# A change to a kernel

A Trainium2 kernel in raw Bass. Each change is traced through the code before it is run; then its result is given, and at the end why.

## The inputs

From the reference program:

~~~python
kernel_name = 'mk_xattn_ffn_d4_seqx_r8_470f25'
~~~

The reference program's inputs, by name, type and shape:

~~~text
x: float32 [4, 512, 128]
ctx_1024: float32 [4, 77, 128]
mask_Bx1xSxS2_ik0: int32 [4, 1, 512, 77]
mask_Bx1xS2_bk0: bool [4, 1, 77]
mask_BxSxS2_ik1: int32 [4, 512, 77]
L0_xattn_Wq: float32 [16, 128, 8]
L0_xattn_Wk: float32 [16, 128, 8]
L0_xattn_Wv: float32 [16, 128, 8]
L0_xattn_out_w: float32 [128, 128]
L0_xattn_out_b: float32 [128]
L0_xattn_coupling: float32 [16]
L0_ffn_fast_b: float32 [16, 16]
L0_ffn_w_fc: float32 [512, 128]
L0_ffn_w_proj: float32 [128, 512]
L0_ffn_u: float32 [512, 16]
L0_ffn_v: float32 [16, 128]
L0_ffn_gate: float32 []
L1_xattn_Wq: float32 [1024, 128]
L1_xattn_Wk: float32 [1024, 128]
L1_xattn_Wv: float32 [1024, 128]
L1_xattn_Wo: float32 [128, 1024]
L1_xattn_bo: float32 [128]
L1_ffn_We: float32 [8, 128, 128]
L1_ffn_be: float32 [8, 128]
L1_ffn_Wg: float32 [128, 8]
L1_ffn_bg: float32 [8]
L2_xattn_Wq: float32 [128, 128]
L2_xattn_Wk: float32 [128, 128]
L2_xattn_Wv: float32 [128, 128]
L2_xattn_Wp: float32 [128, 128]
L2_xattn_bp: float32 [128]
L2_ffn_ln_g: float32 [128]
L2_ffn_ln_b: float32 [128]
L2_ffn_attn_w: float32 [128, 128]
L2_ffn_attn_b: float32 [128]
L2_ffn_gate_w: float32 [128, 8]
L2_ffn_w1: float32 [8, 128, 512]
L2_ffn_b1: float32 [8, 512]
L2_ffn_w2: float32 [8, 512, 128]
L2_ffn_b2: float32 [8, 128]
L2_ffn_next_w: float32 [128, 128]
L2_ffn_next_b: float32 [128]
L3_xattn_wq: float32 [128, 128]
L3_xattn_wk: float32 [128, 128]
L3_xattn_wv: float32 [128, 128]
L3_xattn_w_out: float32 [128, 128]
L3_ffn_attn_nw: float32 [128]
L3_ffn_attn_nb: float32 [128]
L3_ffn_wg: float32 [128, 8]
L3_ffn_inter_w: float32 [8, 128, 512]
L3_ffn_inter_b: float32 [8, 512]
L3_ffn_output_w: float32 [8, 512, 128]
L3_ffn_output_b: float32 [8, 128]
L3_ffn_res_inter_w: float32 [128, 512]
L3_ffn_res_inter_b: float32 [512]
L3_ffn_res_output_w: float32 [512, 128]
L3_ffn_res_output_b: float32 [128]
L3_ffn_res_coef: float32 [128, 2]
~~~

## The kernel

This version passes the check below. Parts that the changes do not touch are left out, as marked.

~~~python
import math
from contextlib import ExitStack
import numpy as np
import concourse.bass as bass
from concourse import mybir
F32 = mybir.dt.float32
BF16 = mybir.dt.bfloat16
I32 = mybir.dt.int32
U32 = mybir.dt.uint32
U8 = mybir.dt.uint8
ALU = mybir.AluOpType
ACT = mybir.ActivationFunctionType
AX = mybir.AxisListType
P = 128
NB = 4
NT = 4
NTOK = NB * NT * P
CK = 77
# ... lines 19 to 27 left out
H16 = 16
BANK_HEADS = [(0, 6), (6, 12), (12, 16)]
ROWS16 = H16 * CK
CHUNKS16 = [(s, min(P, ROWS16 - s)) for s in range(0, ROWS16, P)]
CHUNKS2 = [(0, CK), (CK, CK)]
def head_pieces(chunks):
# ... lines 34 to 39 stand in the diff
    def __init__(self, nc, ctx, name, credit=0):
        self.sem = ctx.enter_context(nc.semaphore(name))
        self.credit = credit
        self.total = credit
        self.base = {}
    def plan(self, phase, per, reps=1):
        self.base[phase] = (self.total, per)
        self.total += per * reps
    def after(self, phase, j=0, b=0):
        base, per = self.base[phase]
        return b * per + (base + j + 1)
class Bank:
    def __init__(self, nc, ctx, name):
        self.t = ctx.enter_context(nc.psum_tensor(name, [P, 512], F32))
        self.full = Event(nc, ctx, name + "_full")
        self.drained = Event(nc, ctx, name + "_drained", credit=1)
    def plan(self, phase, per, reps=1):
        self.full.plan(phase, per, reps)
        self.drained.plan(phase, per, reps)
    def wait_empty(self, pe, phase, j=0, b=0):
        pe.wait_ge(self.drained.sem, self.drained.after(phase, j - 1, b))
    def wait_full(self, eng, phase, j=0, b=0):
        eng.wait_ge(self.full.sem, self.full.after(phase, j, b))
    def wait_drained(self, eng, phase, j=0, b=0):
        eng.wait_ge(self.drained.sem, self.drained.after(phase, j, b))
def spread(ap, axis, n):
    v = ap.unsqueeze(axis)
    shape = list(v.shape)
    shape[axis] = n
    return v.broadcast_to(shape)
STOP = 8
def four_layers(nc, a, out):
    ctx = ExitStack()
    with ctx:
        def sb(name, shape, dt=F32):
            return ctx.enter_context(nc.sbuf_tensor(name, shape, dt))
        def event(name, credit=0):
            return Event(nc, ctx, name, credit)
        S = [Bank(nc, ctx, f"scores{i}") for i in range(3)]
        TB = [Bank(nc, ctx, f"probsT{i}") for i in range(2)]
        O = Bank(nc, ctx, "mixed")
        X = Bank(nc, ctx, "transposed")
        Y = Bank(nc, ctx, "result")
# ... lines 83 to 95 left out
        probT = sb("probT", [P, 10 * P])
        mx = sb("mx", [P, 2, H16])
        rden = sb("rden", [P, 2, H16])
        mix = sb("mix", [P, NT, P])
        mixT = sb("mixT", [P, NT * P])
        hT = sb("hT", [P, NC, 512])
        ident = sb("ident", [P, P])
# ... lines 103 to 109 stand in the diff
        keysT = ctxT[:, :, PAD:PAD + CK]
# ... lines 111 to 117 stand in the diff
        mask3 = sb("mask3", [P, NB * NT, CK], BF16)
        mask_raw = sb("mask_raw", [P, NB * NT, CK], I32)
        src_raw = sb("src_raw", [P, NB, CK], U8)
        src_bias = sb("src_bias", [P, NB, CK], BF16)
        causal = sb("causal", [P, CK])
        w0 = sb("w0", [P, 4, P])
        w3 = sb("w3", [P, 4, P])
        w2 = sb("w2", [P, 4, P])
        wT = sb("wT", [P, 3, P])
        out_wT = sb("out_wT", [P, 2, P])
        rows = sb("rows", [1, 6, P])
        head_bias = sb("head_bias", [P, H16])
# ... lines 130 to 155 left out
        ph = sb("ph", [H16, 24])
        phw = sb("phw", [H16, H16 + 2])
        dg = sb("dg", [H16, H16])
        ones16 = sb("ones16", [H16, P])
# ... lines 160 to 187 left out
        res_w1 = w0[:, :, :].rearrange("p c d -> p (c d)")
# ... lines 189 to 196 left out
        w1oT = big[:, 1, 0:1024].rearrange("p (c d) -> p c d", c=8)
        head_mat = big[:, 1, 1024:3072].rearrange("p (q c d) -> p q c d", q=2, c=8)
        loaded = {}
# ... lines 200 to 205 stand in the diff
        pool_passed = event("pool_passed")
        mv_ready = event("mv_ready")
        ve_ready = event("ve_ready")
# ... lines 209 to 216 left out
        dve_prep = event("dve_prep")
# ... lines 218 to 240 left out
        loads = {n: 0 for n in loaded}
        def load(eng, group, dst, src, **kw):
            loads[group] += 16
            eng.dma_start(dst, src, **kw).then_inc(loaded[group].sem, 16)
# ... lines 245 to 281 left out
        def ln_stats_dve(dve, L, b, j=0):
            if j == 0:
                p = prev_of(L, b)
                if p is None:
                    dve.wait_ge(loaded["x"].sem, 16)
# ... lines 287 to 294 left out
            dve.sem_inc(passed.sem, 1)
# ... lines 296 to 298 left out
        def ln_rstd_pool(pool, L, b, j=0):
            eps = eps12 if (L == "L3f" and j == 1) else eps5
            pool.wait_ge(mv_ready.sem, mv_ready.after(L, j, b))
            pool.tensor_tensor(ve[:, :], mv[:, :, 1], eps[:, :], ALU.add).then_inc(ve_ready.sem, 1)
            pool.wait_ge(ve_ready.sem, ve_ready.after(L, j, b))
            pool.tensor_tensor(rstd[:, :], ve[:, :], minus_half[:, :], ALU.pow).then_inc(rstd_ready.sem, 1)
        def ln_apply_dve(dve, L, b, j=0):
# ... lines 306 to 337 left out
        def front_act(act, L, b, free=None):
# ... lines 339 to 341 left out
            act.activation(xnT[:, :], X.t[:, :], ACT.Copy).then_inc(X.drained.sem, 1)
        def scores_pe(pe, L, b, t, banks=(0, 1, 2)):
# ... lines 344 to 347 left out
            if c["H"] == 16:
                for j in banks:
                    h0, h1 = BANK_HEADS[j]
# ... lines 351 to 365 left out
        def shift_dve(dve, L, b, t):
            c = ATT[L]
            k = 3 if c["bias"] else 1
            H = c["H"]
# ... lines 370 to 378 left out
            if c["bias"]:
                dve.tensor_tensor(m, m, head_bias[:, :], ALU.add).then_inc(max_ready.sem, 1)
                dve.wait_ge(max_ready.sem, max_ready.after(L, k * t + 1, 0) + b * (k * NT))
                dve.tensor_tensor(m, m, head_bias[:, :], ALU.subtract).then_inc(max_ready.sem, 1)
                dve.wait_ge(max_ready.sem, max_ready.after(L, k * t + 2, 0) + b * (k * NT))
            for bk, h0, h1 in parts:
                dve.tensor_tensor(prob[:, t, h0 * CK:h1 * CK].rearrange("p (h k) -> p h k", k=CK),
                                  bk.t[:, 0:(h1 - h0) * CK].rearrange("p (h k) -> p h k", k=CK),
                                  spread(m[:, h0:h1], 2, CK), ALU.subtract).then_inc(bk.drained.sem, 1)
        def exp_act(act, L, b, t):
# ... lines 389 to 393 left out
            n = c["H"] * CK
            act.activation(prob[:, t, 0:n], prob[:, t, 0:n], ACT.Exp, scale=c["scale"]).then_inc(exp_ready.sem, 1)
        def normalise_dve(dve, L, b, t):
            dve.wait_ge(exp_ready.sem, exp_ready.after(L, t, b))
            r = rden[:, t % 2, :]
            dve.tensor_reduce(r, prob[:, t, :].rearrange("p (h k) -> p h k", k=CK), AX.X, ALU.add)\
# ... lines 400 to 402 left out
        def normalise_pool(pool, L, b, t):
            pool.wait_ge(den_ready.sem, den_ready.after(L, 2 * t + 1, 0) + b * (2 * NT))
            v = prob[:, t, :].rearrange("p (h k) -> p h k", k=CK)
            pool.tensor_tensor(v, v, spread(rden[:, t % 2, :], 2, CK), ALU.mult).then_inc(scaled_ready.sem, 1)
        def t_units(L, t):
            if ATT[L]["H"] == 16:
                return [(TB[0], 2 * t, 0, 4), (TB[1], t, 4, 8), (TB[0], 2 * t + 1, 8, 10)]
            return [(TB[t % 2], t // 2, 0, 2)]
        def transposes_pe(pe, L, b, t, units):
            c = ATT[L]
            chunks = CHUNKS16 if c["H"] == 16 else CHUNKS2
            if 0 not in units:
                pass
            elif c["fold"]:
# ... lines 417 to 419 left out
            for k in units:
                bk, u, c0, c1 = t_units(L, t)[k]
                bk.wait_empty(pe, L, u, b)
                for i in range(c0, c1):
                    s, n = chunks[i]
                    last = pe.transpose(bk.t[0:n, (i - c0) * P:(i - c0 + 1) * P], prob[:, t, s:s + n], ident[:, :])
                last.then_inc(bk.full.sem, 1)
# ... lines 427 to 433 stand in the diff
                dst.wait_empty(pe, L, u, b)
                pe.matmul(dst.t[:, 0:P], ones[0:1, :], rows[0:1, c["row"], :], start=True, stop=False)
                for bk, tu, c0, c1 in t_units(L, t):
                    bk.wait_drained(pe, L, tu, b)
                    for i in range(c0, c1):
                        n = chunks[i][1]
                        last = pe.matmul(dst.t[:, 0:P], probT[0:n, i * P:(i + 1) * P], c["V"][0:n, b, i, :],
                                         start=False, stop=i == len(chunks) - 1)
                last.then_inc(dst.full.sem, 1)
            else:
                w = c["dv"] + 1
                O.wait_empty(pe, L, t, b)
                for bk, tu, c0, c1 in t_units(L, t):
# ... lines 447 to 456 stand in the diff
        def probT_act(act, L, b, t, units=(0,)):
            c = ATT[L]
            for k in units:
                bk, u, c0, c1 = t_units(L, t)[k]
                n = P if c["H"] == 16 else CK
                bk.wait_full(act, L, u, b)
                if c1 == 10:
                    r = CHUNKS16[9][1]
                    act.activation(probT[:, c0 * P:(c0 + 1) * P], bk.t[:, 0:P], ACT.Copy)
                    act.activation(probT[0:r, (c0 + 1) * P:c1 * P], bk.t[0:r, P:2 * P], ACT.Copy)\
                        .then_inc(bk.drained.sem, 1)
                else:
                    act.activation(probT[0:n, c0 * P:c1 * P], bk.t[0:n, 0:(c1 - c0) * P], ACT.Copy)\
                        .then_inc(bk.drained.sem, 1)
        def mixed_dve(dve, L, b, t):
            c = ATT[L]
            if c["fold"]:
                bk, u = (O, Y)[t % 2], t // 2
                bk.wait_full(dve, L, u, b)
                ins = dve.tensor_tensor(x[:, b * NT + t, :], x[:, b * NT + t, :], bk.t[:, 0:P], ALU.add)
                ins.then_inc(bk.drained.sem, 1)
                return
            H, dv = c["H"], c["dv"]
            O.wait_full(dve, L, t, b)
            v = O.t[:, 0:H * (dv + 1)].rearrange("p (h e) -> p h e", e=dv + 1)
            r = rden[:, t % 2, 0:H]
            dve.reciprocal(r, v[:, :, dv]).then_inc(den_ready.sem, 1)
            dve.wait_ge(den_ready.sem, den_ready.after(L, t, 0) + b * NT)
            dve.tensor_tensor(mix[:, t, :].rearrange("p (h e) -> p h e", e=dv), v[:, :, 0:dv],
                              spread(r, 2, dv), ALU.mult).then_inc(O.drained.sem, 1)
        def tail_transposes_pe(pe, L, b):
            O.wait_drained(pe, L, NT - 1, b)
            O.wait_empty(pe, L, NT, b)
            for t in range(NT):
                last = pe.transpose(O.t[:, t * P:(t + 1) * P], mix[:, t, :], ident[:, :])
# ... lines 492 to 503 left out
        def tail_act(act, L, b):
# ... lines 505 to 507 left out
            act.activation(mixT[:, :], O.t[:, :], ACT.Copy).then_inc(O.drained.sem, 1)
        def tail_dve(dve, L, b):
            if ATT[L]["fold"]:
                dve.wait_ge(Y.drained.sem, Y.drained.after(L, 1, b))
                dve.wait_ge(O.drained.sem, O.drained.after(L, 1, b))
                dve.sem_inc(x_done.sem, 1)
# ... lines 514 to 519 left out
            dve.sem_inc(x_done.sem, 1)
        def attention_step(eng, name, L, b, t, before=None, ahead=None, front=None, stats=None, tail=None):
# ... lines 522 to 599 left out
        def run_attention(eng, name, L):
# ... lines 601 to 626 left out
            def body(b, last):
# ... lines 628 to 659 left out
                elif name == "act":
                    tail_act(eng, L, b)
                elif name == "dve":
                    tail_dve(eng, L, b)
            front(0)
            head(0, 0)
            head(0, 1)
            with eng.Fori(0, NB - 1) as b:
# ... lines 668 to 766 stand in the diff
                bk.plan(L, 2)
            S[0].plan(L, 2 + NB)
            X.plan(L, 1 + NB)
# ... lines 770 to 774 left out
        def prep1_pe(pe):
            L = "prepL1x"
            pe.wait_ge(loaded["attn1"].sem, LOADS["attn1"])
            def pairs(lhs, rhs, unit):
                for p in range(8):
                    for par, bk in enumerate(pair_banks(p)):
# ... lines 781 to 788 left out
            for i, bk in enumerate((X, Y)):
                bk.wait_empty(pe, L, 0)
                for c in range(4):
                    last = pe.transpose(bk.t[:, c * P:(c + 1) * P], w1o[:, (4 * i + c) * P:(4 * i + c + 1) * P],
                                        ident[:, :])
# ... lines 794 to 796 left out
            for h in range(H16):
                bk = (TB[1], O)[h % 2]
                bk.wait_empty(pe, L, h // 2)
                pe.matmul(bk.t[:, 0:NB * CK], head_mat[:, h % 2, h // 2, :], keysT, start=True, stop=True)\
# ... lines 801 to 816 left out
        def prep1_act(act):
            L = "prepL1x"
            def halves(unit):
                for i in range(2):
                    S[i].wait_full(act, L, unit)
                    act.activation(head_mat[:, 0, 4 * i:4 * i + 4, :], S[i].t[:, :].rearrange("p (c d) -> p c d", c=4),
                                   ACT.Copy).then_inc(S[i].drained.sem, 1)
# ... lines 824 to 834 left out
            for b in range(NB):
# ... lines 836 to 840 left out
                act.activation(V1[0:r, b, 9, :], S[0].t[0:r, P:2 * P], ACT.Copy).then_inc(S[0].drained.sem, 1)
        def prep1_dve(dve):
            L = "prepL1x"
            dve.wait_ge(loaded["mask1"].sem, LOADS["mask1"])
# ... lines 845 to 849 left out
            for b in range(NB):
                v = mask1[:, b * NT:(b + 1) * NT, :]
                dve.tensor_tensor(v, v, spread(src_bias[:, b, :], 1, NT), ALU.min).then_inc(mask_made.sem, 1)
# ... lines 853 to 871 left out
        def prep2_pe(pe):
            L = "prepL2x"
            pe.wait_ge(loaded["attn2"].sem, LOADS["attn2"])
# ... lines 875 to 882 left out
            for h, (bk, src) in enumerate(((S[0], Y), (S[1], O))):
                src.wait_drained(pe, L)
                bk.wait_empty(pe, L)
                pe.matmul(bk.t[:, 0:NB * CK], a2[:, h, :], keysT, start=True, stop=True).then_inc(bk.full.sem, 1)
# ... lines 887 to 891 left out
        def prep2_act(act):
            L = "prepL2x"
            for h, bk in enumerate((Y, O)):
                bk.wait_full(act, L)
                act.activation(a2[:, h, :], bk.t[:, 0:P], ACT.Copy).then_inc(bk.drained.sem, 1)
            X.wait_full(act, L)
            act.activation(wT[:, 0, :], X.t[:, 0:P], ACT.Copy)
            act.activation(out_wT[:, 0, :], X.t[:, P:2 * P], ACT.Copy).then_inc(X.drained.sem, 1)
# ... lines 900 to 922 left out
        def prep_ffn0_dve(dve):
            dve.wait_ge(loaded["ffn0"].sem, LOADS["ffn0"])
            n = 0
            def step(ins):
                nonlocal n
                n += 1
                ins.then_inc(tern.sem, 1)
                dve.wait_ge(tern.sem, n)
# ... lines 931 to 952 left out
            dve.tensor_scalar(bv[:, :], TB[1].t[0:16, 0:P], gate[:, 0:1], None, ALU.mult).then_inc(TB[1].drained.sem, 1)
        TERN_STEPS = 15
        def prep_ffn0_pe(pe):
            L = "prepL0f"
            pe.wait_ge(loaded["ffn0"].sem, LOADS["ffn0"])
# ... lines 958 to 978 left out
        def prep_ffn0_act(act):
            L = "prepL0f"
            TB[0].wait_full(act, L)
            act.activation(lrT[:, :], TB[0].t[0:16, :], ACT.Copy).then_inc(TB[0].drained.sem, 1)
            X.wait_full(act, L)
            act.activation(wfcT[:, :], X.t[:, :], ACT.Copy).then_inc(X.drained.sem, 1)
# ... lines 985 to 1007 left out
        def add_result_dve(dve, L, b):
# ... lines 1009 to 1012 left out
            dve.sem_inc(x_done.sem, 1)
        def run_ffn0(eng, name):
            L = "L0f"
            def squares(b):
                for c, bk in enumerate(FC_BANKS):
                    bk.wait_drained(eng, L, 0, b)
                    eng.tensor_tensor(hT[:, c, :], hT[:, c, :], hT[:, c, :], ALU.mult).then_inc(square_ready.sem, 1)
# ... lines 1020 to 1065 left out
        def run_ffn1(eng, name):
# ... lines 1067 to 1096 left out
            def gate_dve_a(b, k):
                O.wait_full(eng, L, 0, b)
                eng.tensor_tensor(lg[:, :, 0:NE], O.t[:, 0:NT * NE].rearrange("p (t e) -> p t e", t=NT),
                                  spread(bg1[:, :], 1, NT), ALU.add).then_inc(O.drained.sem, 1)
# ... lines 1101 to 1103 left out
            def gate_dve_b(b, k):
                eng.wait_ge(gate_exp.sem, gate_exp.after(L, 0, b))
                eng.sem_inc(passed.sem, 1)
# ... lines 1107 to 1109 left out
                eng.sem_inc(passed.sem, 1)
# ... lines 1111 to 1131 left out
            def combine_dve(b, t):
                xt = x[:, b * NT + t, :]
                m = 6 * t
                for i, bk in enumerate(tile_banks(t)):
                    bk.wait_full(eng, L, t // 2, b)
                    for e in range(4):
                        ins = eng.scalar_tensor_tensor(xt, bk.t[:, e * P:(e + 1) * P], gsel[:, t, 4 * i + e:4 * i + e + 1],
# ... lines 1139 to 1146 left out
            def first(b):
# ... lines 1148 to 1150 left out
                elif name == "act":
                    X.wait_full(eng, L, 0, b)
                    eng.activation(xnT[:, :], X.t[:, :], ACT.Copy).then_inc(logits_in.sem, 1)
            def body(b, last):
# ... lines 1155 to 1164 left out
                elif name == "act":
# ... lines 1166 to 1168 left out
                    eng.activation(gT[:, :], TB[0].t[0:NE, :], ACT.Copy).then_inc(TB[0].drained.sem, 1)
                    if not last:
# ... lines 1171 to 1173 left out
                        eng.activation(mixT[:, :], X.t[:, :], ACT.Copy).then_inc(X.drained.sem, 1)
# ... lines 1175 to 1191 left out
            if name in ("pe", "act"):
                first(0)
                if name == "act":
                    eng.wait_ge(gate_step.sem, gate_step.after(L, 1, 0))
                    eng.activation(ex[:, :, 0:NE], lg[:, :, 0:NE], ACT.Exp).then_inc(gate_exp.sem, 1)
                    eng.activation(mixT[:, :], X.t[:, :], ACT.Copy).then_inc(X.drained.sem, 1)
# ... lines 1198 to 1220 left out
        def run_ffn2(eng, name):
# ... lines 1222 to 1297 left out
            if name == "pe":
                eng.wait_ge(loaded["ffn2"].sem, LOADS["ffn2"])
            if name == "act":
                eng.wait_ge(loaded["ffn2"].sem, LOADS["ffn2"])
            if name == "dve":
                eng.wait_ge(loaded["ffn2"].sem, LOADS["ffn2"])
# ... lines 1304 to 1340 left out
        def run_ffn3(eng, name):
            L = "L3f"
            def front(b):
                if name == "dve":
# ... lines 1345 to 1347 left out
                    eng.tensor_tensor(x_rows(b), x_rows(b), xn[:, :, :], ALU.add).then_inc(base_added.sem, 1)
# ... lines 1349 to 1352 left out
                elif name == "pool":
# ... lines 1354 to 1357 left out
                    eng.sem_inc(pool_passed.sem, 1)
                    eng.tensor_tensor(dst, z[:, :, :], spread(nw_all, 1, NT), ALU.mult).then_inc(normed_ready.sem, 1)
                    eng.wait_ge(normed_ready.sem, normed_ready.after(L, 0, b))
                    eng.sem_inc(pool_passed.sem, 1)
                    eng.tensor_tensor(dst, dst, spread(nb_all, 1, NT), ALU.add).then_inc(normed_ready.sem, 1)
# ... lines 1363 to 1381 left out
            def gate_dve(b):
# ... lines 1383 to 1394 left out
                eng.sem_inc(passed.sem, 1)
# ... lines 1396 to 1398 left out
                eng.sem_inc(passed.sem, 1)
# ... lines 1400 to 1434 left out
            def finish(b):
                if name == "pe":
                    proj_pe(eng, L, b, res_w2, 4, activated)
                elif name == "dve":
                    Y.wait_full(eng, L, 0, b)
                    for t in range(NT):
                        xt = x[:, b * NT + t, :]
                        ins = eng.scalar_tensor_tensor(xt, Y.t[:, t * P:(t + 1) * P],
# ... lines 1443 to 1445 left out
            if name != "pool":
                eng.wait_ge(loaded["ffn3"].sem, LOADS["ffn3"])
            else:
                eng.wait_ge(loaded["ffn3"].sem, LOADS["ffn3"])
# ... lines 1450 to 1500 left out
            elif name == "act":
                for i, bk in enumerate((S[0], S[1], S[2], TB[0])):
                    bk.wait_full(eng, "sent")
                    eng.activation(sentT[:, i * 512:(i + 1) * 512], bk.t[:, :], ACT.Copy).then_inc(bk.drained.sem, 1)
# ... lines 1505 to 1512 left out
            elif name == "dve":
                n = 0
                def step(ins):
                    nonlocal n
                    n += 1
                    ins.then_inc(route_step.sem, 1)
                    eng.wait_ge(route_step.sem, n)
# ... lines 1520 to 1526 left out
                eng.tensor_tensor(weight_of, weight_of, kept, ALU.mult)
                step(eng.tensor_tensor(slot_get, slot, kept, ALU.mult))
                step(eng.tensor_scalar(kept, kept, -float(2 * NTOK), float(2 * NTOK), ALU.mult, ALU.add))
                step(eng.tensor_tensor(slot_put, slot, kept, ALU.add))
# ... lines 1531 to 1535 left out
                for b in range(NB):
                    eng.wait_ge(gathered[b].sem, 16 * NT)
                    for t in range(NT):
                        g = b * NT + t
                        last = eng.scalar_tensor_tensor(x[:, g, :], got[:, g, :], weight_of[:, g:g + 1], x[:, g, :],
                                                        ALU.mult, ALU.add)
                    last.then_inc(x_done.sem, 1)
            elif name == "pool":
# ... lines 1544 to 1555 left out
        def route_constants_pool(pool):
# ... lines 1557 to 1559 left out
            pool.affine_select(out=earlier, in_=earlier, compare_op=ALU.is_gt, fill=0.0, base=0,
                               pattern=[[1, P]], channel_multiplier=-1).then_inc(route_made.sem, 1)
            pool.memset(onesb, 1.0).then_inc(route_made.sem, 1)
# ... lines 1563 to 1569 stand in the diff
        plan_prep1()
        plan_attention("L1x")
        plan_ffn1()
        plan_prep2()
        plan_attention("L2x")
        plan_ffn2()
        plan_prep03("L3x")
# ... lines 1577 to 1597 stand in the diff
            dve.wait_ge(made.sem, MADE)
            n = 1
            def step(ins):
                nonlocal n
                n += 1
# ... lines 1603 to 1612 stand in the diff
                step(dve.tensor_scalar(ph[:, 5:6], ph[:, 4:5], ROUND, -TWO_PI, ALU.subtract, ALU.mult))
# ... lines 1614 to 1635 stand in the diff
        @block.sync
        def _(sp):
            load(sp, "x", x[:, :, :], a["x"].rearrange("b (t p) d -> p (b t) d", p=P))
            load(sp, "ctx", ctx_tok[:, :, :], a["ctx_1024"].rearrange("b k d -> k b d"))
            for i, n in enumerate(("Wq", "Wk", "Wv")):
                load(sp, "w0", w0[:, i, :].rearrange("d (h k) -> d h k", h=H16),
                     a["L0_xattn_" + n].rearrange("h d k -> d h k"))
            load(sp, "w0", w0[:, 3, :], a["L0_xattn_out_w"])
            load(sp, "w0", rows[0:1, 0, :], a["L0_xattn_out_b"].rearrange("(a n) -> a n", a=1))
            load(sp, "const", phw[:, 0:H16], a["phase_weights"])
            load(sp, "const", phw[:, 16:17], a["phase_intrinsic"])
            load(sp, "const", ph[:, 7:8], a["L0_xattn_coupling"].rearrange("(n a) -> n a", a=1))
# ... lines 1648 to 1668 left out
            for i, n in enumerate(("Wq", "Wk", "Wv", "Wp")):
# ... lines 1670 to 1721 left out
            for n in loaded:
                if loads[n]:
                    sp.wait_ge(loaded[n].sem, loads[n])
        @block.gpsimd
        def _(pool):
            for bk in BANKS:
                pool.sem_inc(bk.drained.sem, 1)
            k = [0]
            def step(ins):
                k[0] += 1
                ins.then_inc(pool_step.sem, 1)
                pool.wait_ge(pool_step.sem, k[0])
            pool.memset(ident[:, :], 0.0)
# ... lines 1735 to 1739 left out
            pool.memset(grid[:, :, :], 1.0)
            step(pool.memset(ctxT[:, :, :], 0.0))
            step(pool.affine_select(out=ident[:, :], in_=ident[:, :], compare_op=ALU.not_equal, fill=1.0, base=0,
                                    pattern=[[-1, P]], channel_multiplier=1))
            pool.tensor_copy(identb[:, :], ident[:, :])
            pool.memset(V2[:, :, :, 64], 1.0)
            step(pool.memset(causal[:, :], 0.0))
            step(pool.affine_select(out=causal[:, :], in_=causal[:, :], compare_op=ALU.is_ge, fill=-1e13, base=0,
                                    pattern=[[-1, CK]], channel_multiplier=1))
            step(pool.iota(iota8[:, :], pattern=[[1, NE]], base=0, channel_multiplier=0,
                           allow_small_or_imprecise_dtypes=True))
            step(pool.affine_select(out=blk[:, :], in_=blk[:, :], compare_op=ALU.is_ge, fill=0.0, base=0,
# ... lines 1752 to 1765 stand in the diff
            for L in LAYERS:
                if L in ATT:
                    run_attention(pool, "pool", L)
# ... lines 1769 to 1773 left out
                    run_ffn2(pool, "pool")
                if L == "L3f":
                    route_constants_pool(pool)
# ... lines 1777 to 1786 stand in the diff
                    prep2_act(act)
                if L == "L0f":
                    prep_ffn0_act(act)
# ... lines 1790 to 1795 left out
                if L == "L2f":
                    run_ffn2(act, "act")
                if L == "L3f":
# ... lines 1799 to 1808 stand in the diff
                    prep2_dve(dve)
                if L == "L0f":
                    prep_ffn0_dve(dve)
                if L == "L3x":
                    dve.wait_ge(loaded["mask3"].sem, LOADS["mask3"])
                    dve.tensor_scalar(mask3[:, :, :], mask_raw[:, :, :], 1.0, MASKED, ALU.is_equal, ALU.mult)\
                        .then_inc(mask_made.sem, 1)
                if L == "L1f":
                    dve.wait_ge(loaded["ffn1"].sem, LOADS["ffn1"])
# ... lines 1818 to 1823 left out
                if L == "L2f":
                    run_ffn2(dve, "dve")
                if L == "L3f":
# ... lines 1827 to 1836 stand in the diff
                    prep2_pe(pe)
                if L == "L0f":
                    prep_ffn0_pe(pe)
                if L == "L1x":
                    pe.wait_ge(mask_made.sem, 2 + NB)
                if L == "L3x":
                    pe.wait_ge(mask_made.sem, 3 + NB)
                if L == "L1f":
                    pe.wait_ge(loaded["ffn1"].sem, LOADS["ffn1"])
# ... lines 1846 to 1855 left out
def phase_tables():
    side = 4
    w = np.zeros((H16, H16), np.float32)
    for i in range(H16):
# ... lines 1860 to 1863 left out
    f = np.asarray([[1.0 + 0.1 * h] for h in range(H16)], np.float32)
# ... lines 1865 to 1890 left out
~~~

## The check

Each version is built for the chip and then run in the instruction-level simulator with its race detector on. The run must end, and the outputs must be finite and agree with the reference within bounds. A version can fail by a data race, a semaphore race, a deadlock, NaN or inf, wrong values, a read of memory that it has not written, or a refusal by the build. The simulator fills memory that was never written with NaN and refuses most reads of bytes that still belong to an earlier tile. The race detector takes semaphore waits and drains, with what follows from them, as order. Queue order serves between TensorE's matmuls and transposes, except in the row-tile case below; on another engine it does not order a compute instruction's write after an earlier compute instruction's read, whatever the distance. It also counts as data races, when nothing orders them, two engines on one PSUM bank and 32-partition quadrant, reads included; two matmuls from different row tiles of one tiling mode into one bank and quadrant; and two Pool instructions in which different Q7 cores both read or both write the same 16 partitions, the cores being counted from each operand's start partition. A wait on an engine's compute instruction covers its earlier compute instructions. Most reads of SBUF or PSUM bytes last written under another tensor's name are refused, padding included.

## Change 1, to the kernel above

~~~diff
--- before.py
+++ after.py
@@ -34,6 +34,7 @@
     return [(c, h) for c, (s, n) in enumerate(chunks) for h in range(s // CK, (s + n - 1) // CK + 1)]
 PIECES16 = head_pieces(CHUNKS16)
 PIECES2 = head_pieces(CHUNKS2)
+CHUNK_HEAD = [min(s // CK, H16 - 3) for s, _ in CHUNKS16]
 PAD = P
 T_UNITS = [(0, 4), (4, 8), (8, 10)]
 class Event:
@@ -103,7 +104,7 @@
         identb = sb("identb", [P, P], BF16)
         ones = sb("ones", [1, P])
         blk = sb("blk", [P, H16])
-        grid = sb("grid", [P, 10, H16])
+        grid = sb("grid", [P, 10, 3])
         ctx_all = sb("ctx_tok", [P, NB, P])
         ctx_tok = ctx_all[0:CK, :, :]
         ctxT = sb("ctxT", [P, NB, PAD + CK + PAD])
@@ -111,7 +112,7 @@
         GA = sb("GA", [P, NB, H16, CK])
         GB = sb("GB", [P, NB, H16, CK])
         G2 = sb("G2", [P, NB, 2, CK])
-        V03 = sb("V03", [P, NB, len(PIECES16), 9])
+        V03 = sb("V03", [P, NB, 10, 3, 9])
         V1 = sb("V1", [P, NB, 10, P])
         V2 = sb("V2", [P, NB, 2, 65])
         mask1 = sb("mask1", [P, NB * NT, CK], BF16)
@@ -200,6 +201,7 @@
         for n in ("x", "const", "w0", "ctx", "mask1", "mask3", "ffn0", "attn1", "ffn1", "attn2", "ffn2", "attn3", "ffn3"):
             loaded[n] = event("loaded_" + n)
         made = event("constants_made")
+        rep_made = event("repeated_keys_made")
         pool_step = event("pool_step")
         stats_ready = event("stats_ready")
         passed = event("passed")
@@ -427,7 +429,6 @@
         def mix_pe(pe, L, b, t):
             c = ATT[L]
             chunks = CHUNKS16 if c["H"] == 16 else CHUNKS2
-            pieces = PIECES16 if c["H"] == 16 else PIECES2
             first = True
             if c["fold"]:
                 dst, u = (O, Y)[t % 2], t // 2
@@ -447,10 +448,11 @@
                     bk.wait_drained(pe, L, tu, b)
                     for i in range(c0, c1):
                         n = chunks[i][1]
-                        q = [k for k, (cc, _) in enumerate(pieces) if cc == i]
-                        h0 = pieces[q[0]][1]
-                        last = pe.matmul(O.t[:, h0 * w:(h0 + len(q)) * w], probT[0:n, i * P:(i + 1) * P],
-                                         c["V"][0:n, b, q[0]:q[0] + len(q), :],
+                        if c["H"] == 16:
+                            h0, nh, v = CHUNK_HEAD[i], 3, c["V"][0:n, b, i, :, :]
+                        else:
+                            h0, nh, v = i, 1, c["V"][0:n, b, i, :]
+                        last = pe.matmul(O.t[:, h0 * w:(h0 + nh) * w], probT[0:n, i * P:(i + 1) * P], v,
                                          start=first, stop=i == len(chunks) - 1, skip_group_check=True)
                         first = False
                 last.then_inc(O.full.sem, 1)
@@ -668,99 +670,108 @@
                 body(b, False)
             body(NB - 1, True)
         WINDOW = lambda b, c, h, n: ctxT[:, b, PAD + P * c - CK * h:PAD + P * c - CK * h + n]
+        PREP03_PARTS = 9
+        repT = probT[:, 0:NB * 3 * CK].rearrange("p (b r k) -> p b (r k)", b=NB, r=3)
         def plan_prep03(L):
-            X.plan("prep" + L, 2)
-            O.plan("prep" + L, 1)
+            X.plan("prep" + L, 1)
+            if L == "L0x":
+                O.plan("prep" + L, 1)
             Y.plan("prep" + L, 1)
             for bk in S:
                 bk.plan("prep" + L, NB)
             TB[0].plan("prep" + L, 2)
-            TB[1].plan("prep" + L, 2)
             dve_prep.plan("prep" + L, NB)
-        def prep03_pe(pe, L):
+        def prep03_pe(pe, L, part):
             ph_ = "prep" + L
-            if L == "L0x":
-                pe.wait_ge(made.sem, MADE)
-                pe.wait_ge(loaded["ctx"].sem, 16)
+            first = L == "L0x"
+            wk, wq, wv = (w0[:, 1, :], wT[:, 0, :], w0[:, 2, :]) if first else (wT[:, 1, :], w3[:, 0, :], wT[:, 2, :])
+            if part == 0:
                 X.wait_empty(pe, ph_, 0)
-                for b in range(NB):
-                    last = pe.transpose(X.t[:, b * CK:(b + 1) * CK], ctx_tok[:, b, :], ident[0:CK, 0:CK])
+                if first:
+                    pe.wait_ge(made.sem, MADE)
+                    pe.wait_ge(loaded["ctx"].sem, 16)
+                    for b in range(NB):
+                        last = pe.transpose(X.t[:, b * CK:(b + 1) * CK], ctx_tok[:, b, :], ident[0:CK, 0:CK])
+                else:
+                    pe.wait_ge(loaded["attn3"].sem, LOADS["attn3"])
+                    for i in range(3):
+                        last = pe.transpose(X.t[:, i * P:(i + 1) * P], w3[:, 1 + i, :], ident[:, :])
                 last.then_inc(X.full.sem, 1)
-                pe.wait_ge(loaded["w0"].sem, LOADS["w0"])
-                O.wait_empty(pe, ph_, 0)
-                pe.transpose(O.t[:, 0:P], w0[:, 0, :], ident[:, :]).then_inc(O.full.sem, 1)
-                wk, wq, wv = w0[:, 1, :], wT[:, 0, :], w0[:, 2, :]
-                X.wait_empty(pe, ph_, 1)
-                pe.transpose(X.t[:, 0:P], w0[:, 0, :], ident[:, :]).then_inc(X.full.sem, 1)
-            else:
-                pe.wait_ge(loaded["attn3"].sem, LOADS["attn3"])
-                X.wait_empty(pe, ph_, 0)
-                for i in range(3):
-                    last = pe.transpose(X.t[:, i * P:(i + 1) * P], w3[:, 1 + i, :], ident[:, :])
-                last.then_inc(X.full.sem, 1)
-                O.wait_empty(pe, ph_, 0)
-                pe.transpose(O.t[:, 0:P], w3[:, 0, :], ident[:, :]).then_inc(O.full.sem, 1)
-                X.wait_empty(pe, ph_, 1)
-                pe.transpose(X.t[:, 0:P], w3[:, 0, :], ident[:, :]).then_inc(X.full.sem, 1)
-                wk, wq, wv = wT[:, 1, :], w3[:, 0, :], wT[:, 2, :]
-            Y.wait_empty(pe, ph_, 0)
-            X.wait_drained(pe, ph_, 0)
-            pe.matmul(Y.t[:, 0:NB * CK], wk, keysT, start=True, stop=True).then_inc(Y.full.sem, 1)
-            for b in range(NB):
-                bk = TB[b % 2]
-                bk.wait_empty(pe, ph_, b // 2)
-                for i, (c, h) in enumerate(PIECES16):
-                    n = CHUNKS16[c][1]
-                    last = pe.matmul(bk.t[0:n, i * 8:(i + 1) * 8], WINDOW(b, c, h, n), wv[:, h * 8:(h + 1) * 8],
-                                     start=True, stop=True)
-                last.then_inc(bk.full.sem, 1)
-            O.wait_drained(pe, ph_, 0)
-            for b in range(NB):
+                if first:
+                    pe.wait_ge(loaded["w0"].sem, LOADS["w0"])
+                    O.wait_empty(pe, ph_, 0)
+                    pe.transpose(O.t[:, 0:P], w0[:, 0, :], ident[:, :]).then_inc(O.full.sem, 1)
+            elif part == 1:
+                Y.wait_empty(pe, ph_, 0)
+                X.wait_drained(pe, ph_, 0)
+                pe.matmul(Y.t[:, 0:NB * CK], wk, keysT, start=True, stop=True).then_inc(Y.full.sem, 1)
+            elif part in (2, 3):
+                u = part - 2
+                if u == 0:
+                    pe.wait_ge(rep_made.sem, 1 if first else 2)
+                TB[0].wait_empty(pe, ph_, u)
+                for i in range(2):
+                    for c, (s0, n) in enumerate(CHUNKS16):
+                        k0, h0 = s0 % CK, CHUNK_HEAD[c]
+                        last = pe.matmul(TB[0].t[0:n, (10 * i + c) * 24:(10 * i + c + 1) * 24],
+                                         repT[:, 2 * u + i, k0:k0 + n], wv[:, h0 * 8:(h0 + 3) * 8],
+                                         start=True, stop=True)
+                last.then_inc(TB[0].full.sem, 1)
+            elif part >= 5:
+                b = part - 5
+                if b == 0 and first:
+                    O.wait_drained(pe, ph_, 0)
                 pe.wait_ge(dve_prep.sem, dve_prep.after(ph_, b))
                 for j, (h0, h1) in enumerate(BANK_HEADS):
                     S[j].wait_empty(pe, ph_, b)
                     pe.matmul(S[j].t[:, 0:(h1 - h0) * CK], wq, prob[:, b, h0 * CK:h1 * CK], start=True, stop=True)\
                         .then_inc(S[j].full.sem, 1)
-        def prep03_act(act, L):
+        def prep03_act(act, L, part):
             ph_ = "prep" + L
-            if L == "L0x":
-                act.wait_ge(made.sem, MADE)
-                X.wait_full(act, ph_, 0)
-                act.activation(keysT, X.t[:, 0:NB * CK].rearrange("p (b k) -> p b k", b=NB), ACT.Copy)\
-                    .then_inc(X.drained.sem, 1)
-            else:
-                X.wait_full(act, ph_, 0)
-                act.activation(wT[:, 1:3, :], X.t[:, 0:2 * P].rearrange("p (i d) -> p i d", i=2), ACT.Copy)
-                act.activation(out_wT[:, 1, :], X.t[:, 2 * P:3 * P], ACT.Copy).then_inc(X.drained.sem, 1)
-            O.wait_full(act, ph_, 0)
-            act.activation(wT[:, 0, :], O.t[:, 0:P], ACT.Copy).then_inc(O.drained.sem, 1)
-            X.wait_full(act, ph_, 1)
-            act.activation(z[:, 0, :], X.t[:, 0:P], ACT.Copy).then_inc(X.drained.sem, 1)
-            for b in range(NB):
+            if part == 0:
+                if L == "L0x":
+                    act.wait_ge(made.sem, MADE)
+                    X.wait_full(act, ph_, 0)
+                    act.activation(keysT, X.t[:, 0:NB * CK].rearrange("p (b k) -> p b k", b=NB), ACT.Copy)\
+                        .then_inc(X.drained.sem, 1)
+                    O.wait_full(act, ph_, 0)
+                    act.activation(wT[:, 0, :], O.t[:, 0:P], ACT.Copy).then_inc(O.drained.sem, 1)
+                else:
+                    X.wait_full(act, ph_, 0)
+                    act.activation(wT[:, 1:3, :], X.t[:, 0:2 * P].rearrange("p (i d) -> p i d", i=2), ACT.Copy)
+                    act.activation(out_wT[:, 1, :], X.t[:, 2 * P:3 * P], ACT.Copy).then_inc(X.drained.sem, 1)
+            elif part >= 5:
+                b = part - 5
                 for j, (h0, h1) in enumerate(BANK_HEADS):
                     S[j].wait_full(act, ph_, b)
                     act.activation(GA[:, b, h0:h1, :], S[j].t[:, 0:(h1 - h0) * CK].rearrange("p (h k) -> p h k", k=CK),
                                    ACT.Copy).then_inc(S[j].drained.sem, 1)
-        def prep03_dve(dve, L):
+        def prep03_dve(dve, L, part):
             ph_ = "prep" + L
-            if L == "L0x":
-                dve.wait_ge(made.sem, MADE)
-            Y.wait_full(dve, ph_, 0)
-            for b in range(NB):
+            if part == 1:
+                X.wait_drained(dve, ph_, 0)
+                for r in range(3):
+                    last = dve.tensor_copy(repT[:, :, r * CK:(r + 1) * CK], keysT)
+                last.then_inc(rep_made.sem, 1)
+            if part in (2, 3, 4, 5):
+                b = part - 2
+                Y.wait_full(dve, ph_, 0)
                 dve.tensor_tensor(prob[:, b, :].rearrange("p (h k) -> p h k", k=CK),
                                   spread(Y.t[:, b * CK:(b + 1) * CK], 1, H16), spread(blk[:, :], 2, CK), ALU.mult)\
                     .then_inc(dve_prep.sem, 1)
-            dve.wait_ge(dve_prep.sem, dve_prep.after(ph_, NB - 1))
-            dve.sem_inc(Y.drained.sem, 1)
-            for b in range(NB):
-                bk = TB[b % 2]
-                bk.wait_full(dve, ph_, b // 2)
-                n_full = sum(1 for c, h in PIECES16 if CHUNKS16[c][1] == P)
+                if b == NB - 1:
+                    dve.wait_ge(dve_prep.sem, dve_prep.after(ph_, NB - 1))
+                    dve.sem_inc(Y.drained.sem, 1)
+            if part in (6, 7):
+                u = part - 6
+                TB[0].wait_full(dve, ph_, u)
                 r = CHUNKS16[9][1]
-                dve.tensor_copy(V03[:, b, 0:n_full, 0:8], bk.t[:, 0:8 * n_full].rearrange("p (i e) -> p i e", e=8))
-                dve.tensor_copy(V03[0:r, b, n_full:, 0:8],
-                                bk.t[0:r, 8 * n_full:8 * len(PIECES16)].rearrange("p (i e) -> p i e", e=8))\
-                    .then_inc(bk.drained.sem, 1)
+                for i in range(2):
+                    v = TB[0].t[:, i * 240:(i + 1) * 240].rearrange("p (c m e) -> p c m e", c=10, m=3)
+                    g = spread(grid[:, :, :], 3, 8)
+                    dve.tensor_tensor(V03[:, 2 * u + i, 0:9, :, 0:8], v[:, 0:9, :, :], g[:, 0:9, :, :], ALU.mult)
+                    last = dve.tensor_tensor(V03[0:r, 2 * u + i, 9, :, 0:8], v[0:r, 9, :, :], g[0:r, 9, :, :], ALU.mult)
+                last.then_inc(TB[0].drained.sem, 1)
         def plan_prep1():
             L = "prepL1x"
             for bk in (S[1], S[2], TB[0]):
@@ -1563,7 +1574,8 @@
         POOL_STEPS = 9
         LOADS = {}
         MADE = 1
-        Y.plan("phase", 11)
+        PHB = TB[1]
+        PHB.plan("phase", 11)
         plan_prep03("L0x")
         plan_attention("L0x")
         plan_ffn0()
@@ -1577,21 +1589,25 @@
         plan_attention("L3x")
         plan_ffn3()
         WAVES = 10
+        PHB = TB[1]
         phase_d = event("phase_dve")
         phase_a = event("phase_act")
-        def phase_pe(pe):
-            pe.wait_ge(loaded["const"].sem, LOADS["const"])
+        def start_pe(pe):
             for i in range(WAVES):
-                if i:
+                if i == 0:
+                    pe.wait_ge(loaded["const"].sem, LOADS["const"])
+                    pe.wait_ge(phase_d.sem, 1)
+                else:
                     pe.wait_ge(phase_a.sem, i)
-                else:
-                    pe.wait_ge(phase_d.sem, 1)
-                Y.wait_empty(pe, "phase", i)
-                pe.matmul(Y.t[0:H16, 0:1], phw[:, 0:H16], ph[:, 0:1], start=True, stop=True).then_inc(Y.full.sem, 1)
+                PHB.wait_empty(pe, "phase", i)
+                pe.matmul(PHB.t[0:H16, 0:1], phw[:, 0:H16], ph[:, 0:1], start=True, stop=True)\
+                    .then_inc(PHB.full.sem, 1)
+                if i < PREP03_PARTS:
+                    prep03_pe(pe, "L0x", i)
             pe.wait_ge(phase_d.sem, 1 + 5 * WAVES + 4)
-            Y.wait_empty(pe, "phase", WAVES)
-            pe.matmul(Y.t[:, 0:H16], ones16[:, :], dg[:, :], start=True, stop=True).then_inc(Y.full.sem, 1)
-        def phase_dve(dve):
+            PHB.wait_empty(pe, "phase", WAVES)
+            pe.matmul(PHB.t[:, 0:H16], ones16[:, :], dg[:, :], start=True, stop=True).then_inc(PHB.full.sem, 1)
+        def start_dve(dve):
             dve.memset(ph[:, 0:1], 0.0).then_inc(phase_d.sem, 1)
             dve.memset(ones16[:, :], 1.0)
             dve.wait_ge(loaded["const"].sem, LOADS["const"])
@@ -1603,10 +1619,10 @@
                 ins.then_inc(phase_d.sem, 1)
                 dve.wait_ge(phase_d.sem, n)
             for i in range(WAVES):
-                Y.wait_full(dve, "phase", i)
-                dve.tensor_scalar(ph[:, 1:2], Y.t[0:H16, 0:1], ph[:, 7:8], phw[:, 16:17], ALU.mult, ALU.add)\
-                    .then_inc(Y.drained.sem, 1)
-                Y.wait_drained(dve, "phase", i)
+                PHB.wait_full(dve, "phase", i)
+                dve.tensor_scalar(ph[:, 1:2], PHB.t[0:H16, 0:1], ph[:, 7:8], phw[:, 16:17], ALU.mult, ALU.add)\
+                    .then_inc(PHB.drained.sem, 1)
+                PHB.wait_drained(dve, "phase", i)
                 step(dve.tensor_scalar(ph[:, 2:3], ph[:, 1:2], 0.01, None, ALU.mult))
                 step(dve.tensor_scalar(ph[:, 3:4], ph[:, 2:3], 1.0 / TWO_PI, None, ALU.mult))
                 step(dve.tensor_scalar(ph[:, 4:5], ph[:, 3:4], ROUND, None, ALU.add))
@@ -1614,22 +1630,24 @@
                 if i:
                     dve.wait_ge(phase_a.sem, i)
                 step(dve.tensor_tensor(ph[:, 6:7], ph[:, 5:6], ph[:, 2:3], ALU.add))
+                if i < PREP03_PARTS:
+                    prep03_dve(dve, "L0x", i)
             step(dve.tensor_scalar(ph[:, 3:4], ph[:, 6:7], -1.0, None, ALU.mult))
             step(dve.tensor_tensor(ph[:, 1:2], ph[:, 6:7], ph[:, 3:4], ALU.min))
             step(dve.tensor_scalar(ph[:, 2:3], ph[:, 1:2], math.pi / 2, None, ALU.add))
             dve.wait_ge(phase_a.sem, WAVES + 1)
             step(dve.tensor_scalar(dg[:, :], ident[0:H16, 0:H16], ph[:, 8:9], 0.1, ALU.mult, ALU.mult))
-            Y.wait_full(dve, "phase", WAVES)
-            dve.tensor_copy(head_bias[:, :], Y.t[:, 0:H16]).then_inc(Y.drained.sem, 1)
-            Y.wait_drained(dve, "phase", WAVES)
-        def phase_act(act):
+            PHB.wait_full(dve, "phase", WAVES)
+            dve.tensor_copy(head_bias[:, :], PHB.t[:, 0:H16]).then_inc(PHB.drained.sem, 1)
+            PHB.wait_drained(dve, "phase", WAVES)
+        def start_act(act):
             for i in range(WAVES):
                 act.wait_ge(phase_d.sem, 1 + 5 * (i + 1))
                 act.activation(ph[:, 0:1], ph[:, 6:7], ACT.Sin).then_inc(phase_a.sem, 1)
+                if i < PREP03_PARTS:
+                    prep03_act(act, "L0x", i)
             act.wait_ge(phase_d.sem, 1 + 5 * WAVES + 3)
             act.activation(ph[:, 8:9], ph[:, 2:3], ACT.Sin).then_inc(phase_a.sem, 1)
-        def neighbours_loaded():
-            pass
         LOADS.update({"const": 48, "w0": 80, "ctx": 16, "ffn0": 96, "attn1": 80, "mask1": 32, "ffn1": 64,
                       "attn2": 80, "attn3": 64, "ffn2": 160, "mask3": 16, "ffn3": 14 * 16})
         block = ctx.enter_context(nc.Block())
@@ -1752,14 +1770,15 @@
                                     pattern=[[-8, H16]], channel_multiplier=1))
             step(pool.affine_select(out=blk[:, :], in_=blk[:, :], compare_op=ALU.is_ge, fill=0.0, base=7,
                                     pattern=[[8, H16]], channel_multiplier=-1))
-            step(pool.affine_select(out=grid[:, :, :], in_=grid[:, :, :], compare_op=ALU.is_ge, fill=0.0, base=0,
-                                    pattern=[[P, 10], [-CK, H16]], channel_multiplier=1))
-            step(pool.affine_select(out=grid[:, :, :], in_=grid[:, :, :], compare_op=ALU.is_ge, fill=0.0, base=CK - 1,
-                                    pattern=[[-P, 10], [CK, H16]], channel_multiplier=-1))
-            for c in range(10):
-                q = [i for i, (cc, _) in enumerate(PIECES16) if cc == c]
-                h0 = PIECES16[q[0]][1]
-                last = pool.tensor_copy(V03[:, :, q[0]:q[0] + len(q), 8], spread(grid[:, c, h0:h0 + len(q)], 1, NB))
+            for c, h0 in enumerate(CHUNK_HEAD):
+                last = pool.affine_select(out=grid[:, c, :], in_=grid[:, c, :], compare_op=ALU.is_ge, fill=0.0,
+                                          base=P * c - CK * h0, pattern=[[-CK, 3]], channel_multiplier=1)
+            step(last)
+            for c, h0 in enumerate(CHUNK_HEAD):
+                last = pool.affine_select(out=grid[:, c, :], in_=grid[:, c, :], compare_op=ALU.is_ge, fill=0.0,
+                                          base=CK - 1 - P * c + CK * h0, pattern=[[CK, 3]], channel_multiplier=-1)
+            step(last)
+            last = pool.tensor_copy(V03[:, :, :, :, 8], spread(grid[:, :, :], 1, NB))
             last.then_inc(made.sem, 1)
             assert k[0] == POOL_STEPS, k
             pool.memset(hT[:, :, :], 0.0).then_inc(zeros_made.sem, 1)
@@ -1777,10 +1796,11 @@
                     run_ffn3(pool, "pool")
         @block.scalar
         def _(act):
-            phase_act(act)
+            start_act(act)
             for L in LAYERS:
-                if L in ("L0x", "L3x"):
-                    prep03_act(act, L)
+                if L == "L3x":
+                    for part in range(PREP03_PARTS):
+                        prep03_act(act, L, part)
                 if L == "L1x":
                     prep1_act(act)
                 if L == "L2x":
@@ -1799,10 +1819,11 @@
                     run_ffn3(act, "act")
         @block.vector
         def _(dve):
-            phase_dve(dve)
+            start_dve(dve)
             for L in LAYERS:
-                if L in ("L0x", "L3x"):
-                    prep03_dve(dve, L)
+                if L == "L3x":
+                    for part in range(PREP03_PARTS):
+                        prep03_dve(dve, L, part)
                 if L == "L1x":
                     prep1_dve(dve)
                 if L == "L2x":
@@ -1827,10 +1848,11 @@
                     run_ffn3(dve, "dve")
         @block.tensor
         def _(pe):
-            phase_pe(pe)
+            start_pe(pe)
             for L in LAYERS:
-                if L in ("L0x", "L3x"):
-                    prep03_pe(pe, L)
+                if L == "L3x":
+                    for part in range(PREP03_PARTS):
+                        prep03_pe(pe, L, part)
                 if L == "L1x":
                     prep1_pe(pe)
                 if L == "L2x":
~~~

### Trace

1. The diff in order.
   - `CHUNK_HEAD` is new: the first head of a fixed three-head window for each of the 10 chunks.
   - `grid` shrinks to [P,10,3]. `V03` becomes [P,NB,10,3,9].
   - Event `rep_made` is new.
   - `mix_pe`: moving operand and `O.t` columns come from `CHUNK_HEAD`.
   - prep03 is cut into 9 parts. `repT` is a view of `probT`. `X` is planned once, `O` only for L0x, TB[0] twice, TB[1] not at all. The `z` copy goes.
   - The phase bank moves from `Y` to TB[1] (`PHB`).
   - `start_pe/dve/act` run part i after wave i.
   - Pool builds `grid` per chunk and copies column 8 of `V03`.
   - L3x calls all the parts in a plain loop.

2. `CHUNK_HEAD`: s//77 for s = 0, 128, ..., 1152 gives 0,1,3,4,6,8,9,11,13,14, and the last is clipped to 13. Chunk 0 spans heads 0-1, chunk 4 (rows 512-639) spans 6-8, chunk 9 (1152-1231) spans 14-15, inside window 13-15. Every chunk fits three heads.

3. `grid`: the first select keeps p + 128c - 77h0 - 77m >= 0, the second keeps 76 - (p + 128c - 77(h0+m)) >= 0. Together they mark the rows of head h0+m. The memset of `grid` precedes the waited `step` on `ctxT`. `step(last)` after each loop orders the next access, and the ten selects of a loop touch disjoint columns with the same start partition. Steps: ctxT, ident, causal twice, iota, blk twice, grid twice = 9 = `POOL_STEPS`.

4. SBUF size: `V03` had 25 pieces x 9 x 4 batches x 4 B = 3600 B and now takes 4320 B; `grid` falls from 640 to 120 B. Net growth is 200 B per partition; the full total cannot be formed from the printed lines.

5. `mix_pe`: chunk 0 starts columns 0-26. Chunk 1 (h0=1) covers 9-35: columns 9-26 accumulate and 27-35 overwrite, because `start` cleared the bank's bits, as the Trainium skill's PSUM page states for `has_written`. The masked head contributes 0. Chunk 9 ends at column 144. For H=2 the columns are i*65 with `V2[...,i,:]`, the old piece. Values agree.

6. `repT`: 4x3x77 = 924 columns inside 1280. The largest k0+n is below 77+128 = 205, within 231. DVE waits `X.wait_drained` before copying `keysT`, so ACT's write has landed; PE waits `rep_made` for 1 or 2. In L3x that X wait also follows PE's earlier use of `probT`. Any other user of `probT` lies in left-out lines.

7. V product: TB[0] columns reach (10+9+1)*24 = 480 of 512. DVE reads 0:9 on 128 partitions and chunk 9 on 80, exactly what the matmuls wrote. Each multiply has one PSUM input and one SBUF input (`grid`), which VectorE may take. The later attention transposes wait for TB[0] drained, which covers the `V03` writes.

8. `PHB`: TB[1] has credit 1 and 11 phase units. The wave chain is: PE matmul i waits `phase_a` i and drained i-1; DVE wave i waits PHB full i, runs 5 steps; ACT waits `phase_d` 1+5(i+1). Five steps per wave are present (columns 2 to 6). Alone, the chain advances.

9. Does the chain still advance with the parts between the waves? First trips:
   - Wave 0 and part 0: PE fills X and O; ACT part 0 drains both after Sin 0.
   - Part 1: PE waits X drained and fills Y. DVE part 1, after wave 1, posts `rep_made` = 1.
   - Part 2, u=0: PE waits `rep_made` >= 1. `TB[0].wait_empty(pe, ph_, 0)` waits drained `after(phase, -1)` = base + 0 = 1, met by Pool's credit. The matmuls post TB[0].full = 1. DVE part 2 writes `prob[:,0,:]`.

10. Middle trip, PE wave 3. Its PHB matmul is issued and part 3 begins with u=1. The line is `TB[0].wait_empty(pe, ph_, u)`, which calls `after(phase, 0)` = base + 0 + 1. The base of "prepL0x" on TB[0] is the credit 1, since "phase" now plans only TB[1]. The wait is for `TB[0].drained >= 2`.

11. Who makes the second increment? Before attention, only `last.then_inc(TB[0].drained.sem, 1)` in `prep03_dve` under `if part in (6, 7)`, with u = part - 6. Unit 0 is drained in part 6. `start_dve` calls part 6 after wave 6 of the same loop. DVE parts 3, 4 and 5 touch only `prob`, `Y`, `blk` and `dve_prep`. Pool's credit line adds 1 once, and ACT's parts increment only X, O and S drains.

12. Can DVE reach part 6 while PE stands in part 3? DVE completes wave 3, because PHB matmul 3 precedes part 3, and ACT posts Sin 3. DVE then runs part 3, with Y full already. At wave 4, `PHB.wait_full(dve, "phase", 4)` needs the fifth PHB full. That matmul comes from PE wave 4, queued behind the wait of part 3. PE waits on DVE part 6, DVE waits on PE wave 4. ACT waits for `phase_d` >= 26, which DVE posts only in wave 4. The cycle closes.

13. Could PE pass the wait by hardware reordering? The Trainium skill's TensorE page allows only weight loads to be pulled ahead; matmuls stay in program order, and a semaphore wait in the queue is not skipped. The second PHB dependence also does not help: wave 4's `phase_a` >= 4 is satisfied, but it is never reached.

14. L3x for comparison: there DVE parts 1 to 7 run without waves. PE part 3 blocks until DVE part 6, and DVE needs only X drained, Y full and TB[0] full of unit 0, all posted by then. No cycle there; the stall belongs to L0x, where the parts sit inside the waves.

15. Weighing: masks, windows, operands and the new waits on `repT` hold. The finding is an unconditional wait cycle near the start, PE at TB[0].drained >= 2 against DVE at PHB full 5, on every schedule. Nothing before it yields a race or an unwritten read in the printed lines. The forecast is that the run never ends.

Verdict before the run: it deadlocks (chance of passing: 2 in 100).

### Result

The version deadlocked.

~~~text
DeadlockException: Deadlock detected!
simulate(): machine quiescent with 59 timeline(s) still parked — deadlock:
  core 0 I-1509: parked on SemWait { wait: SyncWait { sync_type: semaphore, id: 108, ant_name: Some("probsT1_full"), wait_mode: sem_ge_imm, wait_value: Some(5), wait_reg: None }, receive_overhead_ns: 7 }
  core 0 I-220: parked on SemWait { wait: SyncWait { sync_type: semaphore, id: 135, ant_name: Some("mv_ready"), wait_mode: sem_ge_imm, wait_value: Some(1), wait_reg: None }, receive_overhead_ns: 35 }
  core 0 I-4015: parked on SemWait { wait: SyncWait { sync_type: semaphore, id: 107, ant_name: Some("probsT0_drained"), wait_mode: sem_ge_imm, wait_value: Some(2), wait_reg: None }, receive_overhead_ns: 29 }
[cut]
~~~

## Trying a fix

Steps 10 to 12 found this: I-4015 waits for probsT0_drained 2, PE's part 3, and I-1509 for probsT1_full 5, DVE's wave 4. The message is cut after I-4015. DVE must drain unit 0 by part 3; moving both units to parts 3 and 4 keeps PE's schedule.

~~~diff
--- before.py
+++ after.py
@@ -763,6 +763,6 @@
                     dve.wait_ge(dve_prep.sem, dve_prep.after(ph_, NB - 1))
                     dve.sem_inc(Y.drained.sem, 1)
-            if part in (6, 7):
-                u = part - 6
+            if part in (3, 4):
+                u = part - 3
                 TB[0].wait_full(dve, ph_, u)
                 r = CHUNKS16[9][1]
~~~

DVE part 3 needs TB[0] full from PE part 2 and PHB matmul 3, both issued before PE blocks in part 3; DVE part 4 needs the unit that PE part 3 then fills. Later parts wait only on earlier or equal ones, and counts are unchanged. L3x also advances. The remaining risk is a race or wrong value hidden by the deadlock, in users of `probT`, `grid` or `z`; the printed waits cover the rest. Chance of passing: 87 in 100.

The patched version passed the check.

The run confirms that the cycle is gone and that no second fault stood behind it under this checker; the patched version was not run on a chip. The patch cures the fault. It gives up slack: DVE takes each V product one part after PE's fill. "DVE must drain unit 0 by part 3" is too strong: leaving DVE's `if part in (6, 7)` and issuing PE's second unit in part 7 also breaks the cycle.

## Why change 1 failed

The rule comes from the code: an engine held at a semaphore wait does not reach its later increment. The Trainium skill's TensorE page keeps matmuls in program order, and its hangs page names unsatisfiable waits as a cause, so a chip would hang too. The earlier kernel ran the whole phase before prep, so no wave stood behind a TB wait.

The trace in hindsight. Steps 10 to 12 decided it. Step 6 is false where it says that any other user of `probT` lies in left-out lines: `probT_act`, which writes it, and `mix_pe`, which reads it, are printed. This does not touch the verdict. In the attention of the same layer both come after the prep matmuls: `probT_act` waits for a full unit that PE posts after its `repT` reads. The uses in the layers before L3x come before DVE's `repT` copy there: ACT's drain of X follows ACT's own earlier writes and PE's transposes into X, and DVE waits for that drain. The patched version's run shows no fault there under this checker. Recounted: 25 pieces, 200 B growth, 480 TB[0] columns, nine Pool steps, and `phase_d` 26 for Sin 4 all hold. Step 14's claim that L3x has no such cycle was not reached by the failing run.

To carry over. When setup parts are interleaved with a cross-engine loop, check for each semaphore wait in part i, bank reuse waits among them, that the engine which posts the awaited increment can reach it without anything that the waiting engine does only after that wait.
